# A change to a kernel

A Trainium2 kernel in raw Bass. Each change is traced through the code before it is run; then its result is given, and at the end why.

## The inputs

From the reference program:

~~~python
kernel_name = 'mk_conv_preact_d2_conv_nchw128_1a9ae1'
~~~

The reference program's inputs, by name, type and shape:

~~~text
x: float32 [16, 128, 64, 64]
L0_conv_g_pos: float32 [3, 128, 128, 3, 3]
L0_conv_g_neg: float32 [3, 128, 128, 3, 3]
L0_conv_bias: float32 [128]
L0_conv_input_factor: float32 []
L0_conv_output_factor: float32 []
L1_conv_Wq: float32 [64, 128]
L1_conv_Wk: float32 [64, 128]
L1_conv_Wv: float32 [64, 128]
L1_conv_B: float32 [64, 64]
L1_conv_Wm: float32 [128, 64]
~~~

## The kernel

This version passes the check below. Parts that the changes do not touch are left out, as marked.

~~~python
from contextlib import ExitStack
import concourse.bass as bass
from concourse import mybir
ALU = mybir.AluOpType
ACT = mybir.ActivationFunctionType
F32 = mybir.dt.float32
F16 = mybir.dt.float16
I16 = mybir.dt.int16
P = 128
B, H, W = 16, 64, 64
NP = 3
IC = 64
GROUP = 4
EPS = 1e-5
ROWS = 16
NG = H // ROWS
PX = ROWS * W
HALF = PX // 2
TILES = ROWS // 4
HPX = 2 * PX
HALVES = 2
STEPS = HALVES * NP
SLOTS = 6 * STEPS
RING = 4
# ... lines 25 to 40 stand in the diff
X_MOMENTS = 15
COMBINE = (20, 0)
DOUBLE = (17, 35)
RESIDUAL = (23, 8)
BIAS = (17, 32)
X1_STATS = (26, 31, 8, 9)
X1_SPREAD = 12
X1_GROUP = 15
LOW = (28, 33, 8, 11)
X1_MOMENTS = 15
LEVEL = (17, 19, 20, 24)
QUANTISE = (18, 20, 21, 25)
SQUARE = (19, 21, 24, 26)
CUBIC = (20, 22, 27, 33)
TRANSFORM = (26, 29, 3, 11)
HIGH = (30, 32, 6, 14)
LAST_ORDER = (("keys_values", 0), ("keys_values", 1), ("sums", 0), ("keys_values", 2), ("sums", 1),
              ("keys_values", 3), ("queries", 0), ("sums", 2), ("queries", 1), ("sums", 3), ("queries", 2),
              ("mix", 0), ("queries", 3), ("mix", 1), ("mix", 2), ("mix", 3))
LEVELS = 127.0
C = 0.6 / LEVELS
ALPHA = 0.1 * C * C
WSCALE = 64.0
STEP = 2.0 ** -8
CSCALE = 4.0
PRODUCTS = 6
KAPPA = C * 0.01 / STEP / CSCALE
CLIP = 16.0 / STEP
ROOT = (KAPPA * ALPHA) ** 0.5
def conv_layers_kernel(nc, x, g_pos, g_neg, bias, in_factor, out_factor, Wq, Wk, Wv, Bm, Wm, out):
    x_v = x.rearrange("b c h w -> c b (h w)")
    out_v = out.rearrange("b c h w -> c b (h w)")
    gp_v = g_pos.rearrange("i o c y x -> o i (c y x)")
    gn_v = g_neg.rearrange("i o c y x -> o i (c y x)")
    ctx = ExitStack()
    with ctx:
        def sb(name, shape, dt=F32):
            return ctx.enter_context(nc.sbuf_tensor(name, shape, dt))
        def sem(name):
            return ctx.enter_context(nc.semaphore(name))
        xr = [sb(f"xr{i}", [P, H * W]) for i in range(RING)]
        f = sb("f", [P, H + 2, W])
        T = sb("T", [P, 2, 3, H // 4, 2, W], F16)
        shared = sb("shared", [P, NP * 4 * 3 * P + 4 * 3 * P])
        y2 = [shared[:, k * PX:(k + 1) * PX] for k in range(2)]
        pieces = [shared[:, 4 * PX + k * HALF:4 * PX + (k + 1) * HALF] for k in range(4)]
        t32 = sb("t32", [P, 3, TILES, 2, W])
        WH = sb("WH", [P, NP, 3, PRODUCTS, P], F16)
        WL = sb("WL", [P, NP, 3, PRODUCTS, P], F16)
        q16 = [sb(f"q16{i}", [P, PX], I16) for i in range(2)]
        m2 = sb("m2", [P, 2, HALF])
# ... lines 92 to 158 left out
        last_pair = ctx.enter_context(nc.psum_tensor("L", [P, 2, HALF], F32))
        L = [last_pair[:, i, :] for i in range(2)]
# ... lines 161 to 171 left out
        consts_made = sem("consts_made")
# ... lines 173 to 218 left out
        passed = [sem("passed0"), sem("passed1")]
        totalled = [sem("totalled0"), sem("totalled1")]
        averaged = [sem("averaged0"), sem("averaged1")]
        spread = [sem("spread0"), sem("spread1")]
        grouped = [sem("grouped0"), sem("grouped1")]
        gstats = [sem("gstats0"), sem("gstats1")]
        gmean = [sem("gmean0"), sem("gmean1")]
        gvar = [sem("gvar0"), sem("gvar1")]
        pool_step = [sem("pool_step0"), sem("pool_step1")]
        scale_made = sem("scale_made")
        scale_ready = sem("scale_ready")
        z_scale = sem("z_scale")
        zf_ready = sem("zf_ready")
        z_made = sem("z_made")
        zl_ready = sem("zl_ready")
        zh_ready = sem("zh_ready")
        last_zf = sem("last_zf")
        last_zl = sem("last_zl")
        kv_ready = sem("kv_ready")
        exp_ready = sem("exp_ready")
        ekv_ready = sem("ekv_ready")
        nd_ready = sem("nd_ready")
        den_log = sem("den_log")
        guess_ready = sem("guess_ready")
        rec_ready = sem("rec_ready")
        refined = sem("refined")
        last_ratio = sem("last_ratio")
        q_ready = sem("q_ready")
        q_copied = sem("q_copied")
        weighted = sem("weighted")
        o_ready = sem("o_ready")
        mix_ready = sem("mix_ready")
        evicted = sem("evicted")
        y_added = [sem("y_added0"), sem("y_added1")]
        second_done = sem("second_done")
        def waits_apart(eng, *waits):
            values = [v if isinstance(v, int) else eng.to_reg(v) for _, v in waits]
            eng.wait_ge(consts_made, 1)
            for (s, _), v in zip(waits, values):
                eng.wait_ge(s, v)
        def turn_pair(n):
            return (A[0], A[1], last_pair)[min(n, 2)]
        def turned(n):
            return turn_pair(n)[:, :, :].rearrange("p a n -> p (a n)")[:, 0:PRODUCTS * P]
        def tap_weights(i):
            return gp[:, i * CK:(i + 1) * CK].rearrange("p (c y x) -> p x y c", y=3, x=3)
        PLACE = ((0, 0), (2, 0), (2, 1), (1, 0), (1, 1), (0, 1))
        block = ctx.enter_context(nc.Block())
        def f_rows(q):
            return f[:, 1 + q * ROWS:1 + (q + 1) * ROWS, :].rearrange("p r w -> p (r w)")
        def integers(q):
# ... lines 270 to 276 stand in the diff
            prev2, prev = images[:2]
            last = B - 1 if isinstance(p, int) and p >= B - 1 else None
            if prev2:
                table = TAIL if last and p - 2 == B - 2 else STEADY
                for k, at in enumerate(table[name]):
                    if at == slot + SLOTS:
                        return p - 2, 2, k
            if prev and (images[2] or not last):
                table = TAIL if last and p - 1 == B - 2 else STEADY
                for k, at in enumerate(table[name]):
                    if at == slot:
                        return p - 1, 3, k
            return None
        def phases(eng, phase):
            phase(0, 0, (False, False, True, True))
            phase(1, 1, (False, True, True, True))
            for p in range(2, 2 + RING):
                phase(p, p % RING, (True, True, True, True))
            with eng.Fori(2 + RING, B - 5, RING) as p:
                for k in range(RING):
                    phase(p + k, (2 + k) % RING, (True, True, True, True))
            phase(B - 2, (B - 2) % RING, (True, True, True, True))
            phase(B - 1, (B - 1) % RING, (True, True, True, False))
            phase(B, B % RING, (True, True, False, False))
        @block.sync
        def _(sp):
            def load(image, m, g):
                cols = slice(g * PX, (g + 1) * PX)
                sp.dma_start(xr[m][:, cols].rearrange("p (a n) -> p a n", a=1),
                             x_v[:, bass.ds(image, 1), cols]).then_inc(loaded[g], 16)
            def store(image, m, k):
                if isinstance(image, int) and image == B - 1:
                    sp.wait_ge(second_done, k + 1)
                else:
                    sp.wait_ge(y_added[k % 2], nth(image, 32, 16 * (k // 2) + 15))
                cols = slice(k * PX, (k + 1) * PX)
                sp.dma_start(out_v[:, bass.ds(image, 1), cols],
                             xr[m][:, cols].rearrange("p (a n) -> p a n", a=1)
                             ).then_inc(stored[k], 16)
            for g in range(NG):
                load(0, 0, g)
            for t, src in ((gp, gp_v), (gn, gn_v)):
                sp.dma_start(t[:, 0:CK], src[:, 0, :]).then_inc(g_loaded[0], 16)
            sp.dma_start(inf[:, :], in_factor.partition_broadcast(P)).then_inc(factors_loaded, 16)
            sp.dma_start(bcol[:, :], bias.rearrange("(c a) -> c a", a=1)).then_inc(factors_loaded, 16)
            sp.dma_start(outf[:, :], out_factor.partition_broadcast(P)).then_inc(factors_loaded, 16)
            for i in range(1, NP):
                sp.dma_start(gp[:, i * CK:(i + 1) * CK], gp_v[:, i, :]).then_inc(g_loaded[i], 16)
                sp.dma_start(gn[:, i * CK:(i + 1) * CK], gn_v[:, i, :]).then_inc(g_loaded[i], 16)
            sp.dma_start(wqk_in[0:IC, :], Wq).then_inc(small_loaded, 16)
            sp.dma_start(wqk_in[IC:P, :], Wk).then_inc(small_loaded, 16)
# ... lines 328 to 337 left out
            def phase(p, m, images):
# ... lines 339 to 342 left out
                if isinstance(p, int) and p == 0:
                    sp.wait_ge(w_turned, 9)
                    sp.wait_ge(sums_made, NP)
                if isinstance(p, int) and p == 1:
                    sp.wait_ge(w_diff, NP)
                    sp.wait_ge(small_turned, 1)
                if nxt and not (isinstance(p, int) and p + 2 >= B):
# ... lines 350 to 355 left out
                    store(p - 1, (m + 3) % RING, 0)
                if not cur:
                    for k in range(NG):
                        store(p - 1, (m + 3) % RING, k)
            phases(sp, phase)
            for k in range(NG):
                sp.wait_ge(stored[k], 16 * B)
        @block.tensor
        def _(pe):
            def turn_weights(i, y):
                if y == 0:
                    pe.wait_ge(sums_made, i + 1)
                d = tap_weights(i)
                n = i * 3 + y
                if n >= 3:
                    pe.wait_ge(w_done, n)
                bank = turned(n)
                for j in range(PRODUCTS):
                    src = d[:, 0 if j == 0 else 2, y, :] if j in (0, 5) else U[:, i, j - 1, y, :]
                    last = nc.tensor.matmul(bank[:, j * P:(j + 1) * P], src,
                                            (eye4 if j == 5 else ident)[:, :], start=True, stop=True)
                last.then_inc(w_turned, 1)
            def turn_small():
                pe.wait_ge(small_loaded, 16 * 7)
                pe.wait_ge(w_done, 9)
                nc.tensor.transpose(L[0][:, 0:P], wqk_in, ident[:, :])
                nc.tensor.transpose(L[0][:, P:P + IC], wv_in[0:IC, :], ident[0:IC, 0:IC])
                nc.tensor.transpose(L[1][:, 0:P], bm_in, ident[:, :])
                nc.tensor.transpose(L[1][:, P:2 * P], wm_in, ident[:, :]).then_inc(small_turned, 1)
            def taps(bank, plane, parity, h, j, fresh):
                pair, e = PLACE[j]
                tiles = slice(2 * h * TILES, 2 * (h + 1) * TILES)
                out = bank.rearrange("p (t w) -> p t w", w=W)
                for y, lo, hi in ((1, 0, W), (0, 1, W), (2, 0, W - 1)):
                    wh, wl = WH[:, plane, y, j, :], WL[:, plane, y, j, :]
                    th, tl = (T[:, part, pair, tiles, e, y - 1 + lo:y - 1 + hi] for part in range(2))
                    to = out[:, :, lo:hi]
                    nc.tensor.matmul(to, wh, th, start=fresh and y == 1, stop=False, skip_group_check=True)
                    nc.tensor.matmul(to, wh, tl, start=False, stop=False, skip_group_check=True)
                    done = nc.tensor.matmul(to, wl, th, start=False, stop=y == 2, skip_group_check=True)
                return done
            def others_read(p, slots, images):
                prev2, prev, cur, nxt = images
                for slot in slots:
                    if slot == X_GROUP and nxt:
                        pe.wait_ge(gvar[0], nth(p + 1, 1, 0))
                    if slot == X1_GROUP and prev:
                        pe.wait_ge(gvar[1], nth(p - 1, 1, 0))
                second_read(p, slots, images)
            def second_read(p, slots, images):
                for slot in slots:
# ... lines 407 to 413 stand in the diff
                prev2, prev, cur, nxt = images
                h, i = divmod(n, NP)
                if j == 2:
                    if i == 0:
                        pe.wait_ge(th_ready, nth(p, NP * NG, NP * (2 * h + 2) - 1))
                        pe.wait_ge(tl_ready, nth(p, NG, 2 * h + 1))
                    if not prev and h == 0:
                        pe.wait_ge(w_done, 3 * (i + 1))
                    if prev or n:
                        pe.wait_ge(m2_copied, nth(p, STEPS, n - 1))
                    if n:
                        others_read(p, range(6 * n - 6, 6 * n), images)
                    elif prev:
                        earlier = (not (isinstance(p, int) and p <= 2), prev2, True, True)
                        others_read(p - 1, range(SLOTS - 6, SLOTS), earlier)
                if j == 1 and (prev or n >= 2):
                    pe.wait_ge(rounded, nth(p, STEPS, n - 2))
                bank = (low_pair if j in (2, 4) else A[n % 2])[:, j // 3, :]
                done = taps(bank, i, parity, h, j, True)
                if j == 4:
                    done.then_inc(low_ready, 1)
                if j == 3:
                    done.then_inc(mid_ready, 1)
            def outer(p, parity, n, j):
                h, i = divmod(n, NP)
                if j == 0:
                    pe.wait_ge(mid_mixed, nth(p, STEPS, n))
                done = taps(A[n % 2][:, j // 5, :], i, parity, h, j, False)
                if j == 5:
                    done.then_inc(conv_ready, 1)
            def group_stats(which, image):
                pe.wait_ge(spread[which], nth(image, 1, 0))
                nc.tensor.matmul(low_pair[:, which, 0:GROUP + 1], gsum[:, :], gin[which][:, :],
                                 start=True, stop=True).then_inc(grouped[which], 1)
            def project(bank, cols, w, parts=range(3), crossed=False):
                high, low = (t[:, cols * IC:(cols + 1) * IC] for t in wqkv)
                for m in parts:
                    lhsT, rhs = ((high, zh[w]), (low, zh[w]), (high, zl[w]))[m]
                    for h in range(2):
                        src = rhs[:, h * HALF:(h + 1) * HALF]
                        out = bank[h * IC:(h + 1) * IC, :]
                        if crossed:
                            src = rhs.rearrange("p (r c n) -> p c r n", r=2, n=QUART)[:, h]
                            out = by_half(out)
                        last = nc.tensor.matmul(out, lhsT, src, start=m == 0, stop=m == 2, skip_group_check=True)
                return last
            def keys_values(image, k, w):
                pe.wait_ge(zh_ready, nth(image, NG, k))
                if isinstance(image, int) and image == 0 and k == 0:
# ... lines 463 to 468 stand in the diff
                    pe.wait_ge(last_zl, k // 2 + 1)
                elif isinstance(image, int) and image == B - 1:
                    pe.wait_ge(zl_ready, nth(image, 2 * NG, k))
                else:
                    pe.wait_ge(zl_ready, nth(image, 2 * NG, 2 * k + 1))
                project(banks[w][0], 1, w, (2,))
                project(banks[w][1], 2, w, (2,)).then_inc(kv_ready, 1)
            def numerator_denominator(image, k, w):
                waits_apart(pe, (ekv_ready, nth(image, NG, k)))
                for out, src in zip(sums[w], (ek[w], ekv[w])):
                    for c in range(2):
                        for r in range(2):
                            rows = slice(r * IC, (r + 1) * IC)
                            last = nc.tensor.matmul(out[c * IC:(c + 1) * IC, r, :], eb2[rows, rows],
                                                    src[rows, c * QUART:(c + 1) * QUART], start=True, stop=True)
                last.then_inc(nd_ready, 1)
            def queries():
                project(low_pair[:, 0, :], 0, 0, crossed=True).then_inc(q_ready, 1)
            def last_queries(k):
                pe.wait_ge(last_ratio, k + 1)
                project(banks[k][0], 0, k, crossed=True).then_inc(q_ready, 1)
            def mix(w, out):
                for part in range(2):
                    at = slice(part * QUART, (part + 1) * QUART)
                    for r in range(2):
                        rows = slice(r * IC, (r + 1) * IC)
                        for c in range(2):
                            cols = slice(c * IC, (c + 1) * IC)
                            last = nc.tensor.matmul(out[r][cols, at], wmf[rows, cols], rec[w][rows, at],
                                                    start=True, stop=True)
                last.then_inc(mix_ready, 1)
# ... lines 500 to 506 stand in the diff
                        others_read(p, range(6 * n, slot), images)
                    elif slot == 0:
                        pe.wait_ge(m2_copied, nth(p - 1, STEPS, STEPS - 1))
                        others_read(p - 1, range(SLOTS - 6, SLOTS), (True, True, True, False))
                    else:
                        others_read(p, range(slot), images)
                    if X_GROUP == slot and images[3]:
# ... lines 514 to 527 stand in the diff
                for slot in range(SLOTS):
                    n, place = divmod(slot, 6)
                    if cur and place < 4:
                        middle(p, m % 2, n, (2, 4, 1, 3)[place], images)
                    if place >= 4 and n == 0 and prev and cur:
                        outer(p - 1, 1 - m % 2, STEPS - 1, (0, 5)[place - 4])
                    if slot == 1 and not cur:
                        outer(p - 1, 1 - m % 2, STEPS - 1, 0)
                        outer(p - 1, 1 - m % 2, STEPS - 1, 5)
                    if place >= 4 and n > 0 and cur:
                        outer(p, m % 2, n - 1, (0, 5)[place - 4])
                    if not prev and slot in (2, 3, 4, 8, 9, 10):
                        turn_weights(1 + slot // 6, place - 2)
                    if not prev and slot == 13:
                        turn_small()
                    if slot == X_GROUP and nxt:
                        pe.wait_ge(m2_copied, nth(p, STEPS, n))
                        second_read(p, range(6 * n, slot), images)
                        group_stats(0, p + 1)
                    if slot == X1_GROUP and prev:
                        if cur:
                            pe.wait_ge(m2_copied, nth(p, STEPS, n))
                            second_read(p, range(6 * n, slot), images)
                        else:
                            second_read(p, range(slot), images)
                        group_stats(1, p - 1)
                    second_layer(p, slot, images)
                if not cur:
                    for stage, k in LAST_ORDER:
                        if stage == "keys_values":
                            keys_values(p - 1, k, k)
                        elif stage == "sums":
                            numerator_denominator(p - 1, k, k)
                        elif stage == "queries":
                            last_queries(k)
                        else:
                            pe.wait_ge(o_ready, nth(p - 1, NG, k))
                            mix(k, banks[k])
            pe.wait_ge(consts_made, 1)
            group_stats(0, 0)
            for y in range(3):
                turn_weights(0, y)
            phases(pe, phase)
        @block.scalar
        def _(act):
            def high_weights(i):
                for y in range(3):
                    n = 3 * i + y
                    act.wait_ge(w_turned, n + 1)
                    nc.scalar.copy(WH[:, i, y, :, :].rearrange("p j o -> p (j o)"), turned(n)).then_inc(w_high, 1)
            def small_weights():
# ... lines 579 to 585 left out
            def level(image, m, q):
# ... lines 587 to 589 left out
                if not (isinstance(image, int) and image == 0 and q < 2):
# ... lines 591 to 593 left out
            def cubic(image, q):
                b = q % 2
                act.wait_ge(quantised, nth(image, NG, q))
                if not (isinstance(image, int) and image == 0):
# ... lines 598 to 600 left out
            def rows_high(image, parity, g):
                act.wait_ge(t_ready, nth(image, NG, g))
                if not (isinstance(image, int) and image == 0):
# ... lines 604 to 626 left out
            def channel_stats(which, src, image, q, before):
                if q == 0:
                    if not (isinstance(image, int) and image == 0):
# ... lines 630 to 658 left out
                    act.wait_ge(minus_made, nth(p, STEPS, n - 1))
                nc.scalar.copy(m2[:, :, :], low_pair[:, :, :]).then_inc(m2_copied, 1)
            def adc_round(p, n, first):
                h, i = divmod(n, NP)
                act.wait_ge(conv_ready, nth(p, STEPS, n))
                if not first or h:
                    act.wait_ge(first_done if i else summed, nth(p, HALVES, h - 1))
                nc.scalar.copy(u[i].rearrange("p (t k c) -> p k t c", k=4, c=W)[:, 0:4:3],
                               A[n % 2][:, :, :].rearrange("p e (t w) -> p e t w", w=W)).then_inc(rounded, 1)
            def double(p, h):
                act.wait_ge(rounded, nth(p, STEPS, NP * h))
                act.wait_ge(inner_made, nth(p, STEPS, NP * h))
                nc.scalar.activation(u[0], u[0], ACT.Identity, scale=2.0).then_inc(doubled, 1)
            def add_bias(p, m, h):
                xh = xr[m][:, h * HPX:(h + 1) * HPX]
                nc.scalar.activation(xh, xh, ACT.Identity, bias=bcol[:, :]).then_inc(biased, 1)
            def z_high(image, m, k, w):
                if k == 0:
                    act.wait_ge(z_scale, nth(image, 1, 0))
                nc.scalar.activation(zh[w], xr[m][:, k * PX:(k + 1) * PX], ACT.Identity,
                                     bias=bi2[:, :], scale=rs[1][:, :]).then_inc(zh_ready, 1)
            def z_split(image, m, k):
                if k == 0:
                    act.wait_ge(z_scale, nth(image, 1, 0))
                if k or not (isinstance(image, int) and image == 0):
                    act.wait_ge(zl_ready, nth(image, 2 * NG, 2 * k - 1))
                nc.scalar.activation(z32[:, :], xr[m][:, k * PX:(k + 1) * PX], ACT.Identity,
                                     bias=bi2[:, :], scale=rs[1][:, :]).then_inc(z_made, 1)
                act.wait_ge(z_made, nth(image, NG, k))
                if k or not (isinstance(image, int) and image == 0):
                    act.wait_ge(q_ready, nth(image, NG, k - 1))
                nc.scalar.copy(zh[0], z32[:, :]).then_inc(zh_ready, 1)
            def exponent(image, k, w):
                act.wait_ge(kv_ready, nth(image, NG, k))
                nc.scalar.activation(ek[w], banks[w][0], ACT.Exp, scale=1.0 / WSCALE).then_inc(exp_ready, 1)
            def guess(image, k, w):
                act.wait_ge(nd_ready, nth(image, NG, k))
                nc.scalar.activation(by_half(ek[w]), sums[w][0], ACT.Ln).then_inc(den_log, 1)
                act.wait_ge(den_log, nth(image, NG, k))
                nc.scalar.activation(rec[w], ek[w], ACT.Exp, scale=-1.0).then_inc(guess_ready, 1)
            def copy_queries(image, k):
                act.wait_ge(q_ready, nth(image, NG, k))
                nc.scalar.copy(q32, low_pair[:, 0, :]).then_inc(q_copied, 1)
            def evict(image, k):
                act.wait_ge(mix_ready, nth(image, NG, k))
                if k >= 2 or not (isinstance(image, int) and image == 0):
                    act.wait_ge(y_added[k % 2], nth(image, 32, 16 * (k // 2) - 1))
                nc.scalar.activation(y2[k % 2].rearrange("p (r c n) -> p c r n", r=2, n=QUART),
                                     low_pair[:, :, :].rearrange("p c (r n) -> p c r n", r=2), ACT.Identity,
                                     scale=1.0 / WSCALE).then_inc(evicted, 1)
            def second_layer(p, m, slot, images):
# ... lines 710 to 722 stand in the diff
            def phase(p, m, images):
                prev2, prev, cur, nxt = images
                first = not prev
                before, two_before, after = (m + 3) % RING, (m + 2) % RING, (m + 1) % RING
                for slot in range(SLOTS):
                    n, place = divmod(slot, 6)
                    if first and slot == 0:
                        level(0, 0, 3)
                    if first and slot == 1:
                        cubic(0, 3)
                    if place == 0 and n < 2 and prev and cur:
                        adc_round(p - 1, STEPS - 2 + n, False)
                    if not cur and slot in (0, 2):
                        adc_round(p - 1, STEPS - 2 + slot // 2, False)
                    if place == 0 and n >= 2 and cur:
                        adc_round(p, n - 2, first)
                    if place == 2 and cur:
                        copy_m2(p, n, first)
                    second_layer(p, m, slot, images)
                    if first and slot in (3, 9):
                        high_weights(1 + slot // 9)
                    if first and slot == 14:
                        small_weights()
                    if nxt and slot in X_STATS:
                        q = X_STATS.index(slot)
                        stats_x(p + 1, after, q, (0, p + 1, q - 1) if q else (1, p - 1, 1) if prev else (0, p, 3))
                    if not cur and slot == X1_STATS[2]:
                        last_stats(before)
                    if prev and cur and slot in X1_STATS[2:]:
                        q = X1_STATS.index(slot)
                        stats_x1(p - 1, before, q,
                                 (1, p - 1, 2) if q == 3 else (0, p + 1, 3) if nxt else (1, p - 1, 1))
                    if cur and slot in X1_STATS[:2]:
                        q = X1_STATS.index(slot)
                        stats_x1(p, m, q, (1, p, 0) if q else (1, p - 1, 3) if prev else (0, p + 1, 3))
                    if cur and slot in DOUBLE:
                        double(p, DOUBLE.index(slot))
                    if cur and slot in BIAS:
                        add_bias(p, m, BIAS.index(slot))
                    if cur and slot in HIGH[2:]:
                        rows_high(p, m % 2, HIGH.index(slot))
                    if nxt and slot in LEVEL:
                        level(p + 1, after, LEVEL.index(slot))
                    if nxt and slot in SQUARE:
                        cubic(p + 1, SQUARE.index(slot))
                    if nxt and slot in HIGH[:2]:
                        rows_high(p + 1, 1 - m % 2, HIGH.index(slot))
                if not cur and prev:
                    z_high(p - 1, before, 0, 0)
                    z_high(p - 1, before, 1, 1)
# ... lines 773 to 780 left out
            act.wait_ge(consts_made, 1)
# ... lines 782 to 797 left out
        def _(dve):
# ... lines 799 to 876 left out
            def group_moments(which, image):
# ... lines 878 to 880 left out
                waits_apart(dve, (gstats[which], nth(image, 1, 0)))
# ... lines 882 to 893 left out
            def mixed(p, slot):
# ... lines 895 to 897 left out
                return () if isinstance(p, int) and p == 0 else (p - 1, STEPS - 1)
            def transform(image, g, mixed):
                dve.wait_ge(f_ready, nth(image, NG, min(g + 1, NG - 1)))
                if not (isinstance(image, int) and image == 0 and g == 0):
                    dve.wait_ge(th_ready, nth(image, NP * NG, NP * g - 1))
                    dve.wait_ge(tl_ready, nth(image, NG, g - 1))
                if mixed:
                    dve.wait_ge(mid_mixed, nth(mixed[0], STEPS, mixed[1]))
# ... lines 906 to 933 left out
            def mix_middle(p, n, images):
# ... lines 935 to 945 left out
                elif prev:
# ... lines 947 to 982 left out
                dve.wait_ge(inner_made, nth(p, STEPS, NP * h + 2))
                nc.vector.tensor_scalar(u[2], u[2], CLIP, -CLIP, ALU.min, ALU.max).then_inc(clipped_last, 1)
                dve.wait_ge(summed, nth(p, HALVES, h))
                dve.wait_ge(clipped_last, nth(p, HALVES, h))
                nc.vector.tensor_tensor(u[1], u[1], u[2], ALU.add).then_inc(combined, 1)
                dve.wait_ge(combined, nth(p, HALVES, h))
                dve.wait_ge(biased, nth(p, HALVES, h))
                nc.vector.scalar_tensor_tensor(out=xh, in0=u[1], scalar=fin[:, :], in1=xh, op0=ALU.mult, op1=ALU.add
                                               ).then_inc(first_done, 1)
            def last_residual(m):
                p, h = B - 1, 1
                dve.wait_ge(rounded, nth(p, STEPS, NP * h + 2))
                dve.wait_ge(inner_made, nth(p, STEPS, NP * h + 2))
                dve.wait_ge(summed, nth(p, HALVES, h))
                dve.wait_ge(biased, nth(p, HALVES, h))
                for c in range(2):
                    cols = slice(c * PX, (c + 1) * PX)
                    xh = xr[m][:, (2 + c) * PX:(3 + c) * PX]
                    nc.vector.tensor_scalar(u[2][:, cols], u[2][:, cols], CLIP, -CLIP, ALU.min, ALU.max
                                            ).then_inc(clipped_last if c else tail_part, 1)
                    if c:
                        dve.wait_ge(clipped_last, nth(p, HALVES, h))
                    else:
                        dve.wait_ge(tail_part, 1)
                    nc.vector.tensor_tensor(u[1][:, cols], u[1][:, cols], u[2][:, cols], ALU.add
                                            ).then_inc(combined if c else tail_part, 1)
                    if c:
                        dve.wait_ge(combined, nth(p, HALVES, h))
                    else:
                        dve.wait_ge(tail_part, 2)
                    nc.vector.scalar_tensor_tensor(out=xh, in0=u[1][:, cols], scalar=fin[:, :], in1=xh,
                                                   op0=ALU.mult, op1=ALU.add).then_inc(first_done if c else tail_part, 1)
            def last_sums(m):
                count = 1.0 * PX
                dve.wait_ge(first_done, HALVES * B)
                for h in range(2):
                    at = 3 * PX + h * HALF
                    nc.vector.bn_stats(hst[:, h, :], xr[m][:, at:at + HALF]).then_inc(tail_stats, 1)
                dve.wait_ge(tail_stats, 2)
                nc.vector.bn_aggr(hmv[:, :], hst[:, 0:2, :].rearrange("p a b -> p (a b)")).then_inc(tail_stats, 1)
                dve.wait_ge(tail_stats, 3)
                nc.vector.tensor_scalar(hch[:, :], hmv[:, 0:1], shift[1][:, :], None, ALU.add).then_inc(tail_stats, 1)
                dve.wait_ge(tail_stats, 4)
                nc.vector.tensor_scalar(moments[1][:, 0, 3:4], hch[:, :], count, None, ALU.mult).then_inc(tail_moments, 1)
                nc.vector.scalar_tensor_tensor(out=hmv[:, 0:1], in0=hch[:, :], scalar=hch[:, :], in1=hmv[:, 1:2],
                                               op0=ALU.mult, op1=ALU.add).then_inc(tail_stats, 1)
                dve.wait_ge(tail_stats, 5)
                nc.vector.tensor_scalar(moments[1][:, 1, 3:4], hmv[:, 0:1], count, None, ALU.mult).then_inc(tail_moments, 1)
                dve.wait_ge(tail_moments, 2)
            def weighted_values(image, k, w):
                dve.wait_ge(exp_ready, nth(image, NG, k))
                nc.vector.scalar_tensor_tensor(out=ekv[w], in0=banks[w][1], scalar=1.0 / WSCALE, in1=ek[w],
                                               op0=ALU.mult, op1=ALU.mult).then_inc(ekv_ready, 1)
            def ratio(image, k, w):
                dve.wait_ge(q_copied, nth(image, NG, k))
                nc.vector.tensor_tensor(sums[w][1], sums[w][1], by_half(q32), ALU.mult).then_inc(weighted, 1)
                dve.wait_ge(guess_ready, nth(image, NG, k))
                nc.vector.tensor_tensor(sums[w][0], sums[w][0], by_half(rec[w]), ALU.mult).then_inc(rec_ready, 1)
                dve.wait_ge(rec_ready, nth(image, NG, k))
                nc.vector.scalar_tensor_tensor(out=by_half(rec[w]), in0=sums[w][0], scalar=2.0, in1=by_half(rec[w]),
                                               op0=ALU.subtract, op1=ALU.mult).then_inc(refined, 1)
                dve.wait_ge(refined, nth(image, NG, k))
                dve.wait_ge(weighted, nth(image, NG, k))
                nc.vector.scalar_tensor_tensor(out=by_half(rec[w]), in0=sums[w][1], scalar=-1.0 / WSCALE,
                                               in1=by_half(rec[w]), op0=ALU.mult, op1=ALU.mult).then_inc(o_ready, 1)
            def last_ratio_of(k):
                image = B - 1
                dve.wait_ge(guess_ready, nth(image, NG, k))
                nc.vector.tensor_tensor(sums[k][0], sums[k][0], by_half(rec[k]), ALU.mult).then_inc(rec_ready, 1)
                dve.wait_ge(rec_ready, nth(image, NG, k))
                nc.vector.scalar_tensor_tensor(out=by_half(rec[k]), in0=sums[k][0], scalar=2.0, in1=by_half(rec[k]),
                                               op0=ALU.subtract, op1=ALU.mult).then_inc(refined, 1)
                dve.wait_ge(refined, nth(image, NG, k))
                nc.vector.tensor_tensor(by_half(rec[k]), sums[k][1], by_half(rec[k]), ALU.mult).then_inc(last_ratio, 1)
            def last_gate(k):
                dve.wait_ge(q_ready, nth(B - 1, NG, k))
                dve.wait_ge(last_ratio, k + 1)
                nc.vector.scalar_tensor_tensor(out=rec[k], in0=banks[k][0], scalar=-1.0 / WSCALE, in1=rec[k],
                                               op0=ALU.mult, op1=ALU.mult).then_inc(o_ready, 1)
            def second_residual(image, m, k, w):
                dve.wait_ge(mix_ready, nth(image, NG, k))
                for h in range(2):
                    xh = xr[m][:, k * PX:(k + 1) * PX].rearrange("p (r c n) -> p c r n", r=2, n=QUART)[:, h]
                    last = nc.vector.scalar_tensor_tensor(out=xh, in0=by_half(banks[w][h]), scalar=1.0 / WSCALE,
                                                          in1=xh, op0=ALU.mult, op1=ALU.add)
                last.then_inc(second_done, 1)
            def last_z_low(image, m, k):
                z32 = (t32[:, :, :, :, :].rearrange("p j t e w -> p (j t e w)")[:, 0:PX],
                       duo_flat[:, 0:PX])[k // 2]
                dve.wait_ge(z_scale, nth(image, 1, 0))
                nc.vector.tensor_scalar(z32, xr[m][:, k * PX:(k + 1) * PX], rs[1][:, :], bi2[:, :],
                                        ALU.mult, ALU.add).then_inc(last_zf, 1)
                dve.wait_ge(last_zf, k // 2 + 1)
                dve.wait_ge(zh_ready, nth(image, NG, k))
                nc.vector.tensor_tensor(zl[k], z32, zh[k], ALU.subtract).then_inc(last_zl, 1)
            def second_layer(p, m, slot, images):
                at = second("KV_DVE", p, slot, images)
                if at:
                    weighted_values(at[0], at[2], 0)
                at = second("SUMS_DVE", p, slot, images)
                if at:
                    ratio(at[0], at[2], 0)
            def phase(p, m, images):
                prev2, prev, cur, nxt = images
                first = not prev
                before, two_before = (m + 3) % RING, (m + 2) % RING
                for slot in range(SLOTS):
                    n, place = divmod(slot, 6)
# ... lines 1091 to 1105 left out
                    if cur and slot in TRANSFORM[2:]:
                        g = TRANSFORM.index(slot)
                        transform(p, g, mixed(p, slot))
# ... lines 1109 to 1129 left out
                    if nxt and slot in TRANSFORM[:2]:
                        transform(p + 1, TRANSFORM.index(slot), mixed(p, slot))
# ... lines 1132 to 1170 left out
        def _(pool):
# ... lines 1172 to 1187 left out
            nc.gpsimd.memset(mhalf[:, :], -0.5).then_inc(consts_made, 1)
            pool.wait_ge(consts_made, 1)
# ... lines 1190 to 1194 left out
            def inverse_std(which, image):
                s = pool_step[which]
                waits_apart(pool, (gvar[which], nth(image, 1, 0)))
# ... lines 1198 to 1200 left out
            def scale_x(image):
                inverse_std(0, image)
                pool.wait_ge(pool_step[0], nth(image, 2, 1))
                if not (isinstance(image, int) and image == 0):
# ... lines 1205 to 1208 left out
                waits_apart(pool, (scale_made, nth(image, 1, 0)))
                nc.gpsimd.tensor_scalar(bi1[:, :], gmv[0][:, 0:1], sc1[:, :], -1.0, ALU.mult, ALU.mult
                                        ).then_inc(scale_ready, 1)
            def scale_z(image):
                inverse_std(1, image)
                waits_apart(pool, (pool_step[1], nth(image, 2, 1)))
                nc.gpsimd.tensor_scalar(bi2[:, :], gmv[1][:, 0:1], rs[1][:, :], -1.0, ALU.mult, ALU.mult
                                        ).then_inc(z_scale, 1)
            def z_rest(image, k):
                for h in range(2):
                    cols = slice(h * HALF, (h + 1) * HALF)
                    waits_apart(pool, (zh_ready, nth(image, NG, k)))
                    nc.gpsimd.tensor_tensor(zl[0][:, cols], z32[:, cols], zh[0][:, cols], ALU.subtract
                                            ).then_inc(zl_ready, 1)
            def z_low(image, m, k, w):
                for h in range(2):
                    c = 2 * k + h
                    done = 2 * (k // 2) + h
                    if done == 0:
                        waits_apart(pool, (z_scale, nth(image, 1, 0)))
                    else:
                        waits_apart(pool, (zl_ready, nth(image, 2 * NG, done - 1)))
# ... lines 1231 to 1237 left out
            def rows_low(image, parity, g):
                for pair in range(3):
                    waits_apart(pool, (th_ready, nth(image, NP * NG, NP * g + pair)))
# ... lines 1241 to 1245 left out
            def add_mix(image, m, k):
                waits_apart(pool, (evicted, nth(image, NG, k)))
                nc.gpsimd.dma_start(xr[m][:, k * PX:(k + 1) * PX], y2[k % 2], accum_op=ALU.add
                                    ).then_inc(y_added[k % 2], 16)
            def second_layer(p, m, slot, images):
                at = second("Z_POOL", p, slot, images)
                if at:
                    z_rest(at[0], at[2])
                at = second("ADD_POOL", p, slot, images)
                if at:
                    add_mix(at[0], (m + at[1]) % RING, at[2])
            def phase(p, m, images):
                prev2, prev, cur, nxt = images
                before, two_before = (m + 3) % RING, (m + 2) % RING
                for slot in range(SLOTS):
# ... lines 1261 to 1298 left out
~~~

## The check

Each version is built for the chip and then run in the instruction-level simulator with its race detector on. The run must end, and the outputs must be finite and agree with the reference within bounds. A version can fail by a data race, a semaphore race, a deadlock, NaN or inf, wrong values, a read of memory that it has not written, or a refusal by the build. The simulator fills memory that was never written with NaN and refuses most reads of bytes that still belong to an earlier tile. The race detector takes semaphore waits and drains, with what follows from them, as order. Queue order serves between TensorE's matmuls and transposes, except in the row-tile case below; on another engine it does not order a compute instruction's write after an earlier compute instruction's read, whatever the distance. It also counts as data races, when nothing orders them, two engines on one PSUM bank and 32-partition quadrant, reads included; two matmuls from different row tiles of one tiling mode into one bank and quadrant; and two Pool instructions in which different Q7 cores both read or both write the same 16 partitions, the cores being counted from each operand's start partition. A wait on an engine's compute instruction covers its earlier compute instructions. Most reads of SBUF or PSUM bytes last written under another tensor's name are refused, padding included.

## Change 1, to the kernel above

~~~diff
--- before.py
+++ after.py
@@ -25,16 +25,16 @@
 KV_PE = (21, 32, 39, 45)
 SUMS_PE = (22, 33, 40, 46)
 KV_ACT = (21, 32, 39, 44)
-MIX_ACT = (32, 40, 44, 57)
 SUMS_ACT = (23, 34, 41, 45)
+MIX_ACT = SUMS_ACT[1:] + (59,)
 Z_ACT = (18, 25, 35, 41)
 KV_DVE = (22, 33, 40, 46)
 SUMS_DVE = (24, 35, 42, 49)
 Z_POOL = (18, 25, 35, 42)
-ADD_POOL = (35, 42, 49, 59)
-TAIL = {"KV_PE": (20, 26, 32, 36), "SUMS_PE": (22, 28, 34, 38), "MIX_PE": (26, 32, 36, 39),
-        "KV_ACT": (20, 26, 32, 36), "SUMS_ACT": (22, 28, 34, 43), "MIX_ACT": (26, 32, 36, 46), "Z_ACT": (18, 23, 29, 35),
-        "KV_DVE": (21, 27, 33, 36), "SUMS_DVE": (23, 29, 35, 44), "Z_POOL": (18, 23, 29, 35), "ADD_POOL": (27, 33, 37, 48)}
+ADD_POOL = (35, 42, 49, 60)
+TAIL = {"KV_PE": (20, 26, 32, 36), "SUMS_PE": (22, 28, 34, 38), "MIX_PE": (28, 34, 38, 39),
+        "KV_ACT": (20, 26, 32, 36), "SUMS_ACT": (22, 28, 34, 43), "MIX_ACT": (28, 34, 43, 46), "Z_ACT": (18, 23, 29, 35),
+        "KV_DVE": (21, 27, 33, 36), "SUMS_DVE": (23, 29, 35, 44), "Z_POOL": (18, 23, 29, 35), "ADD_POOL": (29, 35, 44, 48)}
 X_STATS = (0, 2, 4, 6)
 X_SPREAD = 9
 X_GROUP = 14
@@ -270,7 +270,7 @@
             return q16[q % 2][:, :].bitcast(F16)
         def nth(image, per_image, m, back=0):
             return image * per_image + (m + 1 - back * per_image)
-        STEADY = {"KV_PE": KV_PE, "SUMS_PE": SUMS_PE, "MIX_PE": KV_PE[1:] + (KV_PE[0] + SLOTS,),
+        STEADY = {"KV_PE": KV_PE, "SUMS_PE": SUMS_PE, "MIX_PE": SUMS_PE[1:] + (SUMS_PE[0] + SLOTS,),
                   "KV_ACT": KV_ACT, "SUMS_ACT": SUMS_ACT, "MIX_ACT": MIX_ACT, "Z_ACT": Z_ACT,
                   "KV_DVE": KV_DVE, "SUMS_DVE": SUMS_DVE, "Z_POOL": Z_POOL, "ADD_POOL": ADD_POOL}
         def second(name, p, slot, images):
@@ -407,7 +407,7 @@
                     at = second("MIX_PE", p, slot, images)
                     if at:
                         pe.wait_ge(evicted, nth(at[0], NG, at[2]))
-                    at = second("SUMS_PE", p, slot, images)
+                    at = second("KV_PE", p, slot, images)
                     if at:
                         pe.wait_ge(q_copied, nth(at[0], NG, at[2]))
             def middle(p, parity, n, j, images):
@@ -463,6 +463,8 @@
                     pe.wait_ge(small_done, 1)
                 if w:
                     pe.wait_ge(rounded, STEPS * B)
+                elif k or not (isinstance(image, int) and image == 0):
+                    pe.wait_ge(o_ready, nth(image, NG, k - 1))
                 project(banks[w][0], 1, w, (0, 1))
                 project(banks[w][1], 2, w, (0, 1))
                 if isinstance(image, int) and image == B - 1 and k % 2 == 0:
@@ -500,7 +502,9 @@
             def second_layer(p, slot, images):
                 n, place = divmod(slot, 6)
                 values, mixed, summed_up = (second(name, p, slot, images) for name in ("KV_PE", "MIX_PE", "SUMS_PE"))
-                if mixed or summed_up:
+                if values or mixed:
+                    if mixed:
+                        pe.wait_ge(consts_made, 1)
                     assert not images[2] or 2 <= place < 5
                     if images[2]:
                         pe.wait_ge(m2_copied, nth(p, STEPS, n))
@@ -514,14 +518,13 @@
                         pe.wait_ge(gvar[0], nth(p + 1, 1, 0))
                     if X1_GROUP == slot and images[1]:
                         pe.wait_ge(gvar[1], nth(p - 1, 1, 0))
-                if mixed:
-                    pe.wait_ge(o_ready, nth(mixed[0], NG, mixed[2]))
                 if values:
                     keys_values(values[0], values[2], 0)
+                    queries()
                 if mixed:
+                    waits_apart(pe, (o_ready, nth(mixed[0], NG, mixed[2])))
                     mix(0, (low_pair[:, 0, :], low_pair[:, 1, :]))
                 if summed_up:
-                    queries()
                     numerator_denominator(summed_up[0], summed_up[2], 0)
             def phase(p, m, images):
                 prev2, prev, cur, nxt = images
@@ -710,13 +713,13 @@
                 at = second("KV_ACT", p, slot, images)
                 if at:
                     exponent(at[0], at[2], 0)
+                    copy_queries(at[0], at[2])
                 at = second("MIX_ACT", p, slot, images)
                 if at:
                     evict(at[0], at[2])
                 at = second("SUMS_ACT", p, slot, images)
                 if at:
                     guess(at[0], at[2], 0)
-                    copy_queries(at[0], at[2])
                 at = second("Z_ACT", p, slot, images)
                 if at:
                     z_split(at[0], (m + at[1]) % RING, at[2])
~~~

### Trace

1. Hunks in order.
 - Tables: `MIX_ACT` becomes (34, 41, 45, 59); `ADD_POOL` ends in 60; TAIL moves `MIX_PE`, `MIX_ACT` and `ADD_POOL`.
 - `STEADY`: `MIX_PE` becomes (33, 40, 46, 58), the slots of `SUMS_PE` one piece later.
 - `second_read`: the `q_copied` wait is keyed on `KV_PE` instead of `SUMS_PE`.
 - `keys_values`: for w = 0, a new wait on `o_ready` of piece k-1.
 - PE `second_layer`: the guard becomes `values or mixed`, with a `consts_made` wait; `queries()` moves from the sums slot to the keys slot; the `o_ready` wait moves next to `mix`.
 - ACT `second_layer`: `copy_queries` moves from after `guess` to after `exponent`.
 - Touched: `low_pair`, `banks[0]`, `sums[0]`, `rec[0]`, `q32`, `y2`; `q_ready`, `q_copied`, `o_ready`, `evicted`, `mix_ready`.

2. Slots by hand. STEPS = 6, SLOTS = 36. In a steady phase the PE does KV at 21 (k=0), 32 (k=1), 3 (k=2), 9 (k=3); SUMS at 22, 33, 4, 10; MIX at 33 (k=0), 4 (k=1), 10 (k=2), 22 (k=3). The guarded places are 3, 2, 3, 3 for KV and 3, 4, 4, 4 for MIX. The assertion `2 <= place < 5` holds. In phase B-1, TAIL gives KV at 20, 26, 32 and MIX at 28, 34, that is places 2, 2, 2, 4, 4; it holds too.

3. Is `low_pair` free when the moved `queries()` writes its bank 0? At slot 21, n = 3, the code waits `m2_copied` for step 3 and then reads back slots 18 to 20 through `others_read`. The following mix at slot 22 runs `others_read(p, range(18, 22))`, and slot 21 now matches `KV_PE`, so `q_copied` is waited for. Slots 33, 4 and 10 likewise follow 32, 3 and 9. The next step's `middle` with j == 2 covers the whole previous step, MIX included, through `evicted`. Closed.

4. Does `rec[0]` survive until the later mix? `guess(k)` overwrites `rec[w]`, while `mix(k-1)` reads it. At slot 33 the PE issues mix k=0 and then `numerator_denominator` k=1, whose last matmul increments `nd_ready`. `guess` opens with `act.wait_ge(nd_ready, ...)`, which covers the earlier mix. The same pairing holds at 4, 10 and 22, and in TAIL at 28, 34 and 38; mix k=3 at 39 precedes the last image's sums. Closed by that wait.

5. Are `banks[0]`, `ek` and `q32` reused safely? `keys_values` waits for `o_ready` of k-1, the last instruction of `ratio(k-1)`. For k=1 the value is 4·image+1; for k=0 it is 4·image. It stands behind `exponent(k-1)`, `weighted_values(k-1)` and the multiplication that reads `q32`. `copy_queries(k)` waits for `q_ready(k)`, issued after that wait. These three are ordered.

6. Is `sums[0]` ordered between the PE write and the DVE read? The first lines of `ratio` are
 `dve.wait_ge(q_copied, nth(image, NG, k))` and
 `nc.vector.tensor_tensor(sums[w][1], sums[w][1], by_half(q32), ALU.mult)`.
 It waits for no `nd_ready`; `guess_ready` is waited for only before the next instruction, which handles `sums[w][0]`. Before the change, ACT ran `guess(k)` and then `copy_queries(k)`. `guess` waits for `nd_ready(k)`, so `q_copied(k)` carried the completion of the numerator matmuls.

7. What does `q_copied(k)` carry now? ACT runs `exponent(k)`, waiting `kv_ready(k)`, and then `copy_queries(k)`, waiting `q_ready(k)`. On the PE, `queries()` comes straight after `keys_values` at slot 32 for k=1. The matmuls into `sums[0]` come at slot 33, after an `ekv_ready(1)` wait. So `q_copied(1)` reaches its value, 4·image+2, with no dependence on those matmuls. They stand later on the PE queue, and a completion covers earlier instructions only.

8. Could another DVE wait order it by chance? `weighted_values(1)` waits for `exp_ready`, which stands before the sums. For k=0 a cover is conceivable: SUMS_DVE is slot 24, and the residual at DVE slot 23 depends through the rounding of step 2 on `conv_ready`, incremented at PE slot 23 after the sums at 22.

9. For k=1, `ratio` is at DVE slot 35. The PE's next increments after slot 33 are `conv_ready` of step 4 at slot 35, consumed by ACT's `adc_round` at slot 0 of the next phase, and `mix_ready` of k=0 at slot 33 itself, issued before the sums. `mid_ready` of step 5 comes at slot 33 before `second_layer`. ACT's `double` at slot 35 follows `guess`, but the tables put `COMBINE` for that half at DVE slot 0 of the next phase. For k=2 the sums are at slot 4 and `ratio` at 6, while `conv_ready` of the previous image's last step at PE slot 5 leads to the residual at DVE slot 8. Parts of the DVE phase are left out, so an incidental cover cannot be excluded line by line, but the printed tables give none for k=1 or k=2.

10. Consequence: DVE may read and rewrite `sums[0][1]` while the PE writes it, or before. Both touch the same PSUM bank and quadrants; the Trainium skill's PSUM page names TensorE writing against VectorE access to one bank and quadrant as a collision that the hardware does not arbitrate. The race detector needs only the missing order, not bad timing.

11. Deadlock? PE slot 9 (KV k=3) waits for `o_ready` of k=2, made at DVE slot 6 after ACT slot 5 and PE slot 4. ACT slot 9 evicts k=2 after PE slot 10, which needs `q_copied(3)` from ACT slot 8. In phase B, PE slot 2 needs `q_copied(3)` from ACT slot 0; slot 3 needs `evicted` of k=2 from ACT slot 7 and `o_ready` of k=3 from DVE slot 8. No cycle appears.

12. New operands? There are none: the matmuls, copies and DMAs are old ones in other places. `waits_apart` only adds a wait on `consts_made`, long satisfied. `ADD_POOL` at 60 follows the eviction at 59.

13. Weighing: the buffers around the moved mix are covered, but moving `copy_queries` ahead of `guess` takes away the order that the first multiplication of `ratio` had behind the numerator matmuls. Wrong values could follow, but the unordered PSUM access should be reported first. The forecast is a data race on `sums[0]`, most likely first seen at a piece with k ≥ 1 if k=0 is covered by accident.

Verdict before the run: it fails with a data race (chance of passing: 8 in 100).

### Result

The version failed with a data race.

~~~text
PsumBankConflict: PSUM bank conflict (core 0): DVE READ(L) and the earlier Activation READ(L) both use PSUM bank 6, partitions 0-31, and nothing orders them: the earlier instruction is Activation instruction #148 and engine DVE is only synchronized with Activation instructions through #142.
Prior Instruction I-7612 : ACT Activation wait:S[nd_ready]>=2 out=[dt.float32@shared_set+4096:[[6144, 128], [1, 512]]] in=[dt.float32@L_set:[[1024, 128], [512, 2], [1, 256]], 0, 1, 0] func=ActivationFunctionType.Ln  update:S[den_log]++1
Current Instruction I-10448 : DVE TensorTensor wait:S[q_copied]>=2 out=[dt.float32@L_set+256:[[1024, 128], [512, 2], [1, 256]]] in=[dt.float32@L_set+256:[[1024, 128], [512, 2], [1, 256]], dt.float32@shared_set+5632:[[6144, 128], [1, 512]]] op=AluOpType.mult  update:S[weighted]++1
~~~

## Trying a fix

Steps 6 and 7 find the order that `ratio` lost, but pair it with the PE; the message names ACT. The prior instruction is the `Ln` of `guess`, waiting `nd_ready` >= 2; the current one is the DVE's first multiplication, waiting `q_copied` >= 2: image 0, k = 1. The `Ln` reads columns 0 to 255 of both L banks and the DVE takes columns 256 to 511, so both use bank 6. Moving `copy_queries` into the `KV_ACT` branch puts `q_copied` before the `Ln`, and `ratio` waits for `guess_ready` only after that multiplication. A repair can put the `Ln` and the numerator matmuls before it. Waiting for `guess_ready` first supplies both, since `guess` waits `nd_ready`, and leaves the query copy early. `last_ratio_of` already starts so.

~~~diff
--- before.py
+++ after.py
@@ -1039,6 +1039,6 @@
             def ratio(image, k, w):
                 dve.wait_ge(q_copied, nth(image, NG, k))
+                dve.wait_ge(guess_ready, nth(image, NG, k))
                 nc.vector.tensor_tensor(sums[w][1], sums[w][1], by_half(q32), ALU.mult).then_inc(weighted, 1)
-                dve.wait_ge(guess_ready, nth(image, NG, k))
                 nc.vector.tensor_tensor(sums[w][0], sums[w][0], by_half(rec[w]), ALU.mult).then_inc(rec_ready, 1)
                 dve.wait_ge(rec_ready, nth(image, NG, k))
~~~

`guess_ready` stands behind `den_log` and `nd_ready` of the same piece, so both the ACT read and the PE writes of L precede the multiplication. Counts are unchanged, and no cycle is added: `guess` needs nothing from this `ratio`, which already waited for it one instruction later. `q32`, `rec[0]` and `low_pair` keep their waits. What remains is a second fault in left-out lines, hidden by this early stop, such as an order that had leaned on the old `q_copied`. Chance of passing: 85 in 100.

The patched version passed the check.

The run confirms that waiting for `guess_ready` first is enough for the check; the patched version was not run on a chip. The patch cures the fault but orders more than needed: `den_log` already stands behind both the Ln and `nd_ready`. It also puts the first multiplication behind the Exp that makes `rec[w]`, which that multiplication does not read. The early query copy stays.

## Why change 1 failed

The deciding rule is the check's: two engines on one PSUM bank and quadrant need an order, reads included. The Trainium skill's PSUM page agrees: ScalarE and VectorE collide there, unarbitrated, with wrong data. Before the change, `copy_queries` followed `guess` on ACT, so its completion covered the Ln too. A chip would be exposed if the two overlap; by the printed code, DVE might even run before the matmuls write.

The trace in hindsight. Steps 6 and 7 decided it, and they hold. The pair named differs: the trace followed the PE matmuls against DVE, and step 6 stated that `guess` had carried the order without listing its Ln as a colliding reader.

The result confirms k=1, as steps 9 and 13 expected. Steps 8 and 9 rested partly on left-out DVE lines. That k=0 of image 0 was covered is shown by the first report coming at k=1, since the detector needs only the missing order. That the matmul pair is also unordered is what the printed code suggests, but parts of the DVE program are left out and the message does not name it; the patched version orders that pair too, through `guess_ready`.

To carry over. When an instruction that increments a semaphore moves ahead of other work on its engine, list what its waiters got through that earlier position. For PSUM, include the engine's own accesses to the same bank and quadrant, reads too, since a ScalarE read and a VectorE read also collide.
